# A change to a kernel

A Trainium2 kernel in raw Bass. Each change is traced through the code before it is run; then its result is given, and at the end why.

## The inputs

The reference program's inputs, by name, type and shape:

~~~text
x: float32 [32, 128, 2048]
cond_128: float32 [32, 128]
fside_S_0: float32 [128]
L0_cond_W0: float32 [128, 128]
L0_cond_b0: float32 [128]
L0_cond_W1: float32 [128, 128]
L0_cond_b1: float32 [128]
L0_cond_W2: float32 [128, 8]
L0_cond_b2: float32 [8]
L0_cond_weight: float32 [8, 128, 128, 1]
L0_cond_bias_k: float32 [8, 128]
L0_ffn_W: float32 [2048, 2048]
L0_ffn_bias: float32 [2048]
L0_ffn_A: float32 [16, 16, 2048]
L0_ffn_Bf: float32 [16, 2048, 16]
L0_ffn_coeffs: float32 [16]
L0_ffn_scales: float32 [16]
L1_cond_weight: float32 [128, 32, 9]
L1_cond_c_weight: float32 [128, 128]
L1_ffn_up: float32 [16, 128, 512]
L1_ffn_down: float32 [16, 512, 128]
L1_ffn_perm: int32 [2048]
~~~

## The kernel

This version passes the check below. Parts that the changes do not touch are left out, as marked.

~~~python
import concourse.bass as bass
from concourse import mybir
from contextlib import ExitStack
F32 = mybir.dt.float32
F32R = mybir.dt.float32r
I32 = mybir.dt.int32
ALU = mybir.AluOpType
ACT = mybir.ActivationFunctionType
AX = mybir.AxisListType
P = 128
NB, C, L = 32, 128, 2048
DC = L // P
HALF = L // 2
K = 8
ER = 256
KC = ER // P
G, GC, TAPS, S = 4, 32, 9, 4
Q = L // S
H, M = 16, 512
# ... lines 20 to 24 left out
def wait(eng, sem, value):
    if isinstance(value, int) and value <= 0:
        return
    eng.wait_ge(sem, value)
def fp32(ap):
    return ap.bitcast(F32)
QUADS = 32
ITEMS = 14
RING = 6
LAST = QUADS * ITEMS
HALVES = ((0, 0), (1, 1), (0, 1), (1, 0))
TILES = 32
R11, R12, R21, R22 = range(4)
T_B11, T_B21, T_T2, T_T1, T_T3, T_T4, T_B22 = range(7)
class Shared:
    def __init__(self, nc, ctx):
        def sb(name, shape, dt=F32):
            return ctx.enter_context(nc.sbuf_tensor(name, shape, dt))
        def sem(name):
            return ctx.enter_context(nc.semaphore(name))
        self.kern = sb("kern", [P, L])
        self.u_s = sb("u_s", [P, L + 4])
        self.x1_s = sb("x1_s", [P, 2, HALF])
        self.cbias = sb("cbias", [P, G, NB])
# ... lines 49 to 51 left out
        self.xp = [self.u_s[:, j * (Q + 2):(j + 1) * (Q + 2)] for j in range(3)]
        self.t_s = [self.u_s[:, 2 * (Q + 2) + j * RB:2 * (Q + 2) + (j + 1) * RB] for j in range(2)]
    def load_group(self, eng, x1_d, xp, j, b, g):
        for s in range(S):
            eng.dma_start(xp[s * GC:(s + 1) * GC, 1:Q + 1],
# ... lines 57 to 65 stand in the diff
    return 0 <= q < QUADS // 2
def batch(q, j):
    return 4 * (q % 8) + j
def turn(q, j):
    order = (0, 2, 1, 3) if q == 0 else (1, 3, 0, 2)
    return 4 * q + order.index(j)
# ... lines 72 to 78 stand in the diff
        def sem(name):
            return ctx.enter_context(nc.semaphore(name))
        kern = sh.kern
        tw_hi = [sb(f"tw_hi{k}", [P, 4, 512], F32R) for k in range(7)]
        tw_lo = [sb(f"tw_lo{k}", [P, 4, 512], F32R) for k in range(7)]
# ... lines 84 to 95 stand in the diff
        ring_hi = [sb(f"ring_hi{j}", [P, 4, P], F32R) for j in range(RING)]
        ring_lo = [sb(f"ring_lo{j}", [P, 4, P], F32R) for j in range(RING)]
# ... lines 98 to 119 stand in the diff
        r_s = [[r_early[:, p, :], late[:, p, :], late[:, 2 + p, :], r_early[:, 2 + p, :]] for p in range(2)]
        ps_u, ps_y = [ps_c[:, p, :] for p in range(2)], [ps_c[:, 2 + p, :] for p in range(2)]
        ring_raw = [[raw[2 * p][:, 0:512], raw[2 * p][:, 512:1024], raw[2 * p][:, 0:512], s1[:, p, :],
                     raw[2 * p + 1][:, 0:512], raw[2 * p + 1][:, 512:1024], raw[2 * p][:, 512:1024]] for p in range(2)]
        CW = G * 3 * P
        ctx_w_s, ctx_c_s, fs_s = kern[:, CW:CW + C], kern[:, CW + C:CW + C + NB], kern[:, CW + C + NB:CW + C + NB + G]
# ... lines 126 to 139 stand in the diff
        tw_in = [sem(f"tw_in{j}") for j in range(2)]
        mix_in, mix_out = sem("mix_in"), sem("mix_out")
        ctx_in, cw_zero, ctx_mm = sem("ctx_in"), sem("cw_zero"), sem("ctx_mm")
# ... lines 143 to 150 stand in the diff
        def x1_block(q, p, blk):
            n, sub = blk // 2, blk % 2
            return x1_d[batch(q, 2 * p + n), :, 2 * HALVES[sweep(q)][0] + sub, :]
        def mixes(q):
# ... lines 155 to 167 stand in the diff
                    if ITEMS * q + t >= first:
                        slot(q, t)
        @block.sync
        def _(sp):
            def load_a(c):
                dc, _ = chunk_of(2 * c)
                wait(sp, ahi_ready, c - 1)
                wait(sp, alo_ready, c - 1)
# ... lines 176 to 197 stand in the diff
            for n, (c, cols) in enumerate(pieces):
                sp.dma_start(b_s[c][:, cols], lora_b[c * P:(c + 1) * P, cols]).then_inc(b_in[n], 16)
# ... lines 200 to 203 left out
            load_a(1)
            for t in range(1, TILES):
# ... lines 206 to 226 stand in the diff
                if q == 16:
                    for jj in range(4):
                        sp.wait_ge(u_out[jj], 16 * QUADS // 2)
                sp.dma_start(raw[j], u_d[HALVES[sweep(q)][1], b, :, :]).then_inc(x_or_u_in[j], 16)
            def load_r(q, p, blk):
                sp.wait_ge(sh.r_out[p][blk], 16 * q)
                sp.dma_start(r_s[p][blk], x1_block(q, p, blk)).then_inc(r_in[p][blk], 16)
            def load_mix(q, i, c):
# ... lines 235 to 242 stand in the diff
                    sp.dma_start(mix[:, 2 * e:2 * e + 2, :], weff_d[oh, dc * P:(dc + 1) * P, :]
                                 .rearrange("p (b n) -> p b n", b=2)[:, :, c * 256:(c + 1) * 256]).then_inc(mix_in, 16)
            def slot(q, t):
                made, following = first_sweeps(q), first_sweeps(q + 1)
                if made and following and q % 8 == 7 and t == 3:
                    sp.wait_ge(r_set, 8 * (q + 1))
                    load_bias(1)
# ... lines 250 to 254 left out
                if following:
                    if t in (2, 3):
                        load_x(q + 1, 2 * (t - 2) + 1)
                    if t in (4, 5):
                        load_x(q + 1, 2 * (t - 4))
                elif q + 1 < QUADS:
# ... lines 261 to 263 left out
                        load_r(q + 1, t - 5, R11)
                    if t in (12, 13):
# ... lines 266 to 272 stand in the diff
                    if t == 4:
                        for p in range(2):
                            for blk in range(4):
                                sp.wait_ge(sh.r_out[p][blk], 16 * 25)
# ... lines 277 to 283 stand in the diff
                sp.wait_ge(sh.r_out[p][R22], 16 * QUADS)
        @block.tensor
        def _(pe):
            def lora(t):
# ... lines 288 to 290 left out
                wait(pe, tile_sum, t - 1)
                for kc in range(KC):
                    if t < 2:
                        pe.wait_ge(blo_ready, 2 * half + kc + 1)
                    for w, b in ((a_hi, b_hi), (a_hi, b_lo), (a_lo, b_hi)):
                        for n in range(2):
                            at = half * HALF + n * 512
                            mm = nc.tensor.matmul(acc[t % 2][:, n * 512:(n + 1) * 512], w[j][:, kc, :],
                                                  b[:, kc, at:at + 512],
                                                  start=(kc == 0 and w is a_hi and b is b_hi),
                                                  stop=(kc == KC - 1 and w is a_lo))
                mm.then_inc(tile_mm, 1)
# ... lines 303 to 312 stand in the diff
                                          agg[:, j, :], start=True, stop=True)
                mm.then_inc(u_mm, 1)
            def product(q, t):
                g, k, p = ITEMS * q + t, t // 2, t % 2
                pe.wait_ge(lo_ready, g + 1)
                if q % 8 == 0 and p == 0:
                    if q == 0:
                        pe.wait_ge(twlo_ready, 28)
                        pe.wait_ge(tile_sum, TILES)
                    else:
                        pe.wait_ge(twlo_ready, 28 + 4 * (7 * (q // 8 - 1) + k + 1))
                if k in (0, 2, 4, 5):
                    bank, first = ps_u[p], k == 0
                    wait(pe, u_read[p], 4 * q + (0, None, 1, None, 2, 3)[k])
                else:
                    bank, first = ps_y[p], k in (1, 3)
# ... lines 329 to 335 left out
            for t in range(TILES):
                lora(t)
                if t == 0:
                    pe.wait_ge(cond_in, 4 * 16)
                    nc.tensor.matmul(ps_h0, w0_s[:], cond_s[:], start=True, stop=True).then_inc(mlp_mm, 1)
                elif t == 1:
                    pe.wait_ge(mlp_in, 6 * 16)
                    pe.wait_ge(mlp_act, 1)
                    nc.tensor.matmul(ps_h1, w1_s[:], h0[:], start=True, stop=True).then_inc(mlp_mm, 1)
# ... lines 345 to 356 stand in the diff
                product(q, t)
                if q == 0 and t in (0, 1):
                    make_u(0, 2 * t + 1)
                if first_sweeps(q + 1) and t in (6, 7, 8, 9):
                    make_u(q + 1, (1, 3, 0, 2)[t - 6])
                if q == 19 and t == 0:
                    pe.wait_ge(ctx_in, 16 * 6)
                    pe.wait_ge(u_ready, 4 * QUADS // 2)
# ... lines 365 to 370 left out
        def source_ready(eng, q, k, p):
            if k in (0, 1, 5):
                j = 2 * p + (k == 5)
                if first_sweeps(q):
                    eng.wait_ge(u_ready, turn(q, j) + 1)
                else:
                    eng.wait_ge(x_or_u_in[j], 16 * (q + 1))
            else:
                eng.wait_ge(s_ready, 8 * q + {2: 4, 3: 0, 4: 2, 6: 6}[k] + p + 1)
        @block.scalar
        def _(act):
            act.dma_start(co_s[:], coeffs).then_inc(cond_in, 16)
            act.dma_start(sc_s[:], scales).then_inc(cond_in, 16)
            act.dma_start(cond_s[:], cond_t).then_inc(cond_in, 16)
            act.dma_start(w0_s[:], w0).then_inc(cond_in, 16)
            def split_b(n):
                c, cols = pieces[n]
                act.wait_ge(bsc_ready, n + 1)
                nc.scalar.activation(b_hi[:, c, cols], b_s[c][:, cols], ACT.Copy).then_inc(bhi_ready, 1)
            def split_a(c):
                act.wait_ge(a_in[c % 2], 16 * (c // 2) + 16)
# ... lines 392 to 412 stand in the diff
            act.wait_ge(mlp_in, 6 * 16)
            act.wait_ge(mlp_mm, 1)
            nc.scalar.activation(h0[:], ps_h0, ACT.Gelu, bias=b0_s[:]).then_inc(mlp_act, 1)
            split_a(1)
            act.wait_ge(mlp_mm, 2)
            nc.scalar.activation(h1[:], ps_h1, ACT.Gelu, bias=b1_s[:]).then_inc(mlp_act, 1)
            for c in range(DC):
                if c >= 1 and c + 1 < DC:
                    split_a(c + 1)
# ... lines 422 to 439 stand in the diff
                source_ready(act, q, k, p)
                wait(act, item_mm, g - RING + 1)
                if g < RING:
                    act.wait_ge(tile_mm, TILES)
                nc.scalar.activation(ring_hi[g % RING][:].rearrange("p a n -> p (a n)"), ring_raw[p][k],
                                     ACT.Copy).then_inc(hi_ready, 1)
            def store_r(q, p, blk):
# ... lines 447 to 452 left out
                act.dma_start(x1_block(q, p, blk), r_s[p][blk]).then_inc(sh.r_out[p][blk], 16)
            def store_u(q, j):
                act.wait_ge(u_ready, turn(q, j) + 1)
                act.dma_start(u_d[HALVES[sweep(q)][1], batch(q, j), :, :], raw[j]).then_inc(u_out[j], 16)
            def load_tw(n, k):
                oh, dh = HALVES[n]
# ... lines 459 to 466 left out
            def split_tw(n, k):
                act.wait_ge(tw_in[k % 2], 16 * ((3 if k % 2 else 4) * (n - 1) + k // 2 + 1))
                nc.scalar.activation(tw_hi[k][:], fp32(tw_lo[k][:]), ACT.Copy).then_inc(twhi_ready, 1)
            def store_mix(q, i, c):
                act.wait_ge(t_ready, 16 + 4 * (mix_count(q) + c + 1))
                act.dma_start(t_d[sweep(q), i, :, :, c * 256:(c + 1) * 256], mix[:]).then_inc(mix_out, 16)
            def slot(q, t):
# ... lines 474 to 488 left out
                for n in range(1, 4):
                    at = ITEMS * (q - 8 * n + 1) + t
# ... lines 491 to 498 left out
            quads(slot, -4)
            for p in range(2):
                store_r(QUADS - 1, p, R12)
        @block.gpsimd
        def _(pool):
# ... lines 504 to 518 stand in the diff
                nc.gpsimd.tensor_tensor(b12, b12, b11, ALU.subtract).then_inc(t_ready, 1)
# ... lines 520 to 522 left out
                pool.wait_ge(twlo_ready, 7 * i + 1)
# ... lines 524 to 526 left out
            def u_has_come(q, j):
                if first_sweeps(q):
                    pool.wait_ge(u_ready, turn(q, j) + 1)
                else:
                    pool.wait_ge(x_or_u_in[j], 16 * (q + 1))
            def u_is_stored(q, j):
                if first_sweeps(q):
                    pool.wait_ge(u_out[j], 16 * (q + 1))
            def sum1(q, p):
# ... lines 536 to 538 left out
                if q == 0:
                    pool.wait_ge(tile_mm, TILES)
                nc.gpsimd.tensor_tensor(s1[:, p, :], a21, a22, ALU.add).then_inc(s_ready, 1)
# ... lines 542 to 558 left out
            def residual(q, p, blk):
                if not first_sweeps(q):
                    return
                j, sub = 2 * p + blk // 2, blk % 2
                here = slice(sub * 512, (sub + 1) * 512)
                pool.wait_ge(x_or_u_in[j], 16 * (q + 1))
                pool.wait_ge(bias_in, 16 * (sweep(q) + 1))
# ... lines 566 to 573 stand in the diff
                pool.wait_ge(mix_in, 32 * (n + 1))
# ... lines 575 to 580 left out
                pool.wait_ge(t_ready, 16 + 4 * n + 3)
# ... lines 582 to 588 stand in the diff
                    pool.dma_start(ctx_c_s, cond_t).then_inc(ctx_in, 16)
                    for r in range(S):
                        pool.dma_start(fs_s[r * GC:(r + 1) * GC, :], fside).then_inc(ctx_in, 16)
                    pool.wait_ge(cw_zero, 1)
                    pool.wait_ge(u_mm, 4 * QUADS // 2)
                    nc.gpsimd.memset(sh.u_s[:, 0:1], 0.0).then_inc(sh.pad_ready, 1)
                    nc.gpsimd.memset(sh.u_s[:, Q + 1:Q + 3], 0.0).then_inc(sh.pad_ready, 1)
                    nc.gpsimd.memset(sh.u_s[:, 2 * Q + 3:2 * Q + 4], 0.0).then_inc(sh.pad_ready, 1)
                    return
                s = part - 1
                for tau in (-1, 0, 1):
# ... lines 600 to 604 left out
                    pool.dma_start(dst[:, :, off:off + n * GC],
                                   conv_w[:, :, kr * GC:(kr + n) * GC]).then_inc(sh.cw_in, 16)
            def slot(q, t):
# ... lines 608 to 630 left out
        def _(dve):
            dve.wait_ge(cond_in, 4 * 16)
            nc.vector.tensor_tensor(cs[:], co_s[:], sc_s[:], ALU.mult).then_inc(sm_step, 1)
            dve.wait_ge(sm_step, 1)
            def scale_b(n):
                c, cols = pieces[n]
                dve.wait_ge(b_in[n], 16)
                nc.vector.tensor_scalar(b_s[c][:, cols], b_s[c][:, cols], cs[:, c:c + 1], None,
                                        ALU.mult).then_inc(bsc_ready, 1)
            def split_b(n):
                c, cols = pieces[n]
                dve.wait_ge(bhi_ready, n + 1)
                nc.vector.tensor_tensor(b_lo[:, c, cols], b_s[c][:, cols], fp32(b_hi[:, c, cols]),
                                        ALU.subtract).then_inc(blo_ready, 1)
            def split_a(c):
                dve.wait_ge(ahi_ready, c + 1)
                wait(dve, tile_mm, 2 * c - 2)
                nc.vector.tensor_tensor(a_lo[c % 2][:], a_s[c % 2][:], fp32(a_hi[c % 2][:]),
# ... lines 649 to 658 stand in the diff
                nc.vector.tensor_tensor(tw_lo[k][:, i, :], source, fp32(tw_hi[k][:, i, :]),
                                        ALU.subtract).then_inc(twlo_ready, 1)
            def softmax():
                dve.wait_ge(mlp_in, 6 * 16)
                dve.wait_ge(mlp_mm, 3)
                nc.vector.tensor_tensor(logits[:], ps_lg, b2_s[:], ALU.add).then_inc(sm_step, 1)
                dve.wait_ge(sm_step, 2)
                nc.vector.reduce_max(peak[:], logits[:], AX.X).then_inc(sm_step, 1)
                dve.wait_ge(sm_step, 3)
                nc.vector.tensor_scalar(logits[:], logits[:], peak[:], None, ALU.subtract).then_inc(sm_step, 1)
                dve.wait_ge(mlp_act, 3)
                nc.vector.reduce_sum(total[:], expo[:], AX.X).then_inc(sm_step, 1)
# ... lines 671 to 697 stand in the diff
                nc.vector.tensor_tensor(raw[j].rearrange("p (c o) -> p c o", o=P),
                                        ps_v[:, n % 2, :].rearrange("p (c o) -> p c o", o=P),
                                        bc[:, j, :].unsqueeze(1).to_broadcast([P, 8, P]), ALU.add).then_inc(u_ready, 1)
# ... lines 701 to 710 left out
            for c in range(DC):
# ... lines 712 to 731 stand in the diff
                q, t = divmod(g, ITEMS)
# ... lines 733 to 738 left out
            def take(g):
# ... lines 740 to 745 left out
                if k in (0, 2, 3, 5):
                    if first_sweeps(q):
                        dve.wait_ge(r_set, residuals(q, p, blk))
# ... lines 749 to 754 left out
                nc.vector.tensor_tensor(r_s[p][blk], bank, r_s[p][blk], ALU.add).then_inc((u_read if on_u else y_read)[p], 1)
            def split_tw(n, k, part):
                dve.wait_ge(twhi_ready, 28 + 7 * (n - 1) + k + 1)
                nc.vector.tensor_tensor(tw_lo[k][:, part, :], fp32(tw_lo[k][:, part, :]), fp32(tw_hi[k][:, part, :]),
                                        ALU.subtract).then_inc(twlo_ready, 1)
            def slot(q, t):
# ... lines 761 to 765 left out
                if ITEMS * q + t + 4 < LAST:
# ... lines 767 to 776 stand in the diff
                        for part in range(2):
                            split_tw(n, at // 2, 2 * (at % 2) + part)
                if q == 20 and t == 0:
                    dve.wait_ge(ctx_mm, 1)
                    nc.vector.tensor_tensor(sh.cbias[:], ps_v[:, 0, 0:G * NB].rearrange("p (g b) -> p g b", g=G),
                                            fs_s.unsqueeze(2).to_broadcast([P, G, NB]), ALU.add)
            quads(slot, -4)
            take(LAST - 1)
def layer1_block(nc, sh, x1_d, up, down, perm, ident, z_d, y_d, out):
    with ExitStack() as ctx:
        def sb(name, shape, dt=F32):
            return ctx.enter_context(nc.sbuf_tensor(name, shape, dt))
        def sem(name):
            return ctx.enter_context(nc.semaphore(name))
# ... lines 791 to 802 left out
        x1_s = [rear[:, 2 + j, :].rearrange("p (s q) -> p s q", s=S) for j in range(2)]
# ... lines 804 to 806 left out
        id_s = sb("id_s", [P, P])
# ... lines 808 to 835 left out
        stage = [sh.kern[:, j * M:(j + 1) * M] for j in range(4)]
# ... lines 837 to 914 left out
        def before(k, h, n=1):
# ... lines 916 to 919 left out
        def _(sp):
            sp.dma_start(id_s[:], ident).then_inc(small_in, 16)
# ... lines 922 to 927 left out
            def load_final(k, h, parity):
# ... lines 929 to 942 left out
                sp.dma_start(x1_s[j], x1_d[b, :, :, c * P:(c + 1) * P]).then_inc(x1_in[j], 16)
            def load_last_x1(v):
                b, c = last_unit(v)
                if v == 0:
                    for j in range(2):
                        sp.wait_ge(z_out[j], 64 * (NB // 2))
# ... lines 949 to 951 left out
                sp.dma_start(last_x1[v], x1_d[b, :, :, c * P:(c + 1) * P]).then_inc(last_x1_in[v], 16)
# ... lines 953 to 1056 left out
        def _(pe):
# ... lines 1058 to 1077 left out
            def conv(k, h):
# ... lines 1079 to 1084 left out
                acc = ps_conv[pair_of(k, h)]
# ... lines 1086 to 1133 left out
        def _(act):
            def split_kernel(g):
                here = slice(3 * g * P, 3 * (g + 1) * P)
                nc.scalar.activation(cw_hi[:].rearrange("p a b -> p (a b)")[:, here], cw_stage[:, here],
                                     ACT.Copy).then_inc(wsplit_hi, 1)
            def split_weights(n):
                act.wait_ge(w_in[n % 4], 16 * (n // 4 + 1))
                nc.scalar.activation(chunks[n][0], stage[n % 4], ACT.Copy).then_inc(wsplit_hi, 1)
            def split_x(k, h):
                u, j, _, _ = conv_unit(k, h)
                act.wait_ge(xp_in[xp_of(k, h)], 64 * xp_loads(k, h))
                if isinstance(k, int) and u == 2:
                    act.wait_ge(sh.pad_ready, 7)
                wait(act, conv_done, u - 1 if paired(k, h) else u)
                nc.scalar.activation(xp_pair[pair_of(k, h)][0], xp[xp_of(k, h)], ACT.Copy).then_inc(xhi_ready, 1)
            def split_t(k, h):
                s, j = H * k + h, h % 2
                act.wait_ge(t_in[j], 16 * (H // 2 * k + h // 2 + 1))
                wait(act, up_done, t_users(k, h))
                if isinstance(k, int) and s == STEPS - LEAD + 1:
                    act.wait_ge(conv_done, STEPS)
                nc.scalar.activation(t_pair(k, h)[0], t_s[j], ACT.Copy).then_inc(thi_ready, 1)
            act.wait_ge(sh.cw_in, 16 * 12)
            split_kernel(0)
            act.wait_ge(sh.pad_ready, 3)
# ... lines 1159 to 1161 left out
            def gelu(k, h, mc):
# ... lines 1163 to 1166 left out
                if by_scalar(k, h, mc):
                    act.wait_ge(gelu_done, MC * s + mc + 1)
                    act.wait_ge(down_done, MC * (s - 1) + mc + 1)
                    nc.scalar.activation(g_hi[:, mc, :], g_s[:, mc, :], ACT.Copy).then_inc(ghi_scalar, 1)
            def step(k, h, parity):
# ... lines 1172 to 1193 left out
                if exists(k, h, 0):
# ... lines 1195 to 1197 left out
                    nc.scalar.activation(y_s[j][:], ps_y[:, 0, :], ACT.Copy).then_inc(y_ready, 1)
# ... lines 1199 to 1208 left out
        def _(dve):
            def split_kernel(g):
                here = slice(3 * g * P, 3 * (g + 1) * P)
# ... lines 1212 to 1226 left out
            def split_t(k, h):
                s, j = H * k + h, h % 2
                dve.wait_ge(thi_ready, s + 1)
                wait(dve, up_done, t_users(k, h))
                if isinstance(k, int) and s == STEPS - LEAD + 1:
                    dve.wait_ge(conv_done, STEPS)
                hi, lo = t_pair(k, h)
                nc.vector.tensor_tensor(lo, t_s[j], fp32(hi), ALU.subtract).then_inc(tlo_ready, 1)
            def take_z(k, h):
                u, j, b, g = conv_unit(k, h)
                dve.wait_ge(zt_done, u + 1)
                if isinstance(k, int) and u == 0:
                    for p in range(2):
                        for blk in range(4):
                            dve.wait_ge(sh.r_out[p][blk], 16 * QUADS)
# ... lines 1242 to 1249 left out
            def take_final(k, h):
# ... lines 1251 to 1255 left out
                nc.vector.tensor_tensor(o_s[j].rearrange("p (q s) -> p q s", s=S),
                                        ps_f[:, 0, :].rearrange("p (q s) -> p q s", s=S),
                                        x1_s[j].rearrange("p s q -> p q s"), ALU.add).then_inc(o_ready, 1)
# ... lines 1259 to 1298 left out
            for v in range(H):
# ... lines 1300 to 1304 left out
                nc.vector.tensor_tensor(last_sum[v % 4].rearrange("p (q s) -> p q s", s=S),
                                        last_ps[v % 2].rearrange("p (q s) -> p q s", s=S),
                                        last_x1[v].rearrange("p s q -> p q s"), ALU.add).then_inc(last_o, 1)
def build(nc, x, cond_t, fside, w0, b0, w1, b1, w2, b2, cond_w, bias_k, w_t, bias, lora_a, lora_b, coeffs, scales,
# ... lines 1309 to 1315 stand in the diff
    x1_d = scratch("x1_d", [NB, C, S, Q])
    z_d = [scratch(f"z_d{j}", [L, RB]) for j in range(2)]
    y_d = [scratch(f"y_d{j}", [L, RB]) for j in range(2)]
# ... lines 1319 to 1325 stand in the diff
    import concourse.bacc as bacc
    from concourse.bass_utils import run_bass_kernel_spmd
    def v(name):
        return np.asarray(inputs[name])
    def by_phase(a):
        return a.reshape(*a.shape[:-1], Q, S).swapaxes(-1, -2).reshape(a.shape)
    def by_partition(a):
        return a.reshape(KC, P).T
    def repeat_rank(a):
        return np.broadcast_to(a[:, None], (16, 16)).reshape(ER)
    arrays = {
        "x": by_phase(v("x")),
        "cond_t": v("cond_128").T,
        "fside": v("fside_S_0").reshape(G, GC).T,
# ... lines 1340 to 1346 stand in the diff
        "lora_a": by_phase(v("L0_ffn_A").reshape(ER, L)),
        "lora_b": by_phase(v("L0_ffn_Bf").transpose(0, 2, 1).reshape(ER, L)),
        "coeffs": by_partition(repeat_rank(v("L0_ffn_coeffs"))),
        "scales": by_partition(repeat_rank(v("L0_ffn_scales"))),
        "conv_w": v("L1_cond_weight").reshape(G, GC, GC, TAPS)[..., ::-1].transpose(2, 0, 3, 1).reshape(GC, G, TAPS * GC),
        "ctx_w": v("L1_cond_c_weight").T,
        "up": v("L1_ffn_up").transpose(1, 0, 2),
        "down": v("L1_ffn_down").reshape(H, MC, P, P).transpose(2, 0, 1, 3).reshape(P, H, MC * P),
        "perm": v("L1_ffn_perm").reshape(H, P).T,
# ... lines 1356 to 1367 left out
~~~

## The check

Each version is built for the chip and then run in the instruction-level simulator with its race detector on. The run must end, and the outputs must be finite and agree with the reference within bounds. A version can fail by a data race, a semaphore race, a deadlock, NaN or inf, wrong values, a read of memory that it has not written, or a refusal by the build. The simulator fills memory that was never written with NaN and refuses most reads of bytes that still belong to an earlier tile. The race detector takes semaphore waits and drains, with what follows from them, as order. Queue order serves between TensorE's matmuls and transposes, except in the row-tile case below; on another engine it does not order a compute instruction's write after an earlier compute instruction's read, whatever the distance. It also counts as data races, when nothing orders them, two engines on one PSUM bank and 32-partition quadrant, reads included; two matmuls from different row tiles of one tiling mode into one bank and quadrant; and two Pool instructions in which different Q7 cores both read or both write the same 16 partitions, the cores being counted from each operand's start partition. A wait on an engine's compute instruction covers its earlier compute instructions. Most reads of SBUF or PSUM bytes last written under another tensor's name are refused, padding included.

## Change 1, to the kernel above

~~~diff
--- before.py
+++ after.py
@@ -57,9 +57,13 @@
                           x1_d[b, g * GC:(g + 1) * GC, s, :]).then_inc(self.xp_in[j], 16)
 def chunk_of(tile):
     group, w = divmod(tile, 4)
-    return 8 * (group // 4) + group % 4 + 4 * (w // 2), w % 2
+    return 8 * (group % 2) + group // 2 + 4 * (w // 2), w % 2
 def resident(tile):
-    return tile < TILES // 2 and tile % 2 == 0
+    return tile % 8 in (0, 2)
+def room(tile):
+    return tile if tile < 6 else (6 + (tile - 6) % 10) % 10 if (tile - 6) % 10 < 4 else (tile - 6) % 10 - 4
+def turns(tile):
+    return sum(room(t) == room(tile) for t in range(tile + 1))
 def sweep(q):
     return q // 8
 def first_sweeps(q):
@@ -72,7 +76,7 @@
 def residuals(q, p, blk):
     return 8 * q + ((R11, 0), (R11, 1), (R22, 0), (R22, 1), (R21, 0), (R21, 1), (R12, 0), (R12, 1)).index((blk, p)) + 1
 def layer0_block(nc, sh, x, cond_w, bias_k, cond_t, w0, b0, w1, b1, w2, b2, w_t, bias, lora_a, lora_b, coeffs, scales,
-                 conv_w, ctx_w, fside, att_d, aggb_d, weff_d, t_d, u_d, x1_d):
+                 conv_w, ctx_w, fside, ident, aggb_d, aggw_d, weff_d, t_d, u_d, x1_d):
     with ExitStack() as ctx:
         def sb(name, shape, dt=F32, into=ctx):
             return into.enter_context(nc.sbuf_tensor(name, shape, dt))
@@ -84,12 +88,18 @@
         x_n2 = sb("x_n2", [P, 2, HALF])
         raw_n1, raw_n2 = sb("raw_n1", [P, 2, HALF]), sb("raw_n2", [P, 2, HALF])
         agg, bc = sb("agg", [P, 4, P]), sb("bc", [P, 4, P])
-        att_s = sb("att_s", [P, NB * K])
+        w2_s, b0_s, b1_s, b2_s = sb("w2_s", [P, K]), sb("b0_s", [P, 1]), sb("b1_s", [P, 1]), sb("b2_s", [NB, K])
+        logits, expo = sb("logits", [NB, K]), sb("expo", [NB, K])
+        peak, total, inverse = sb("peak", [NB, 1]), sb("total", [NB, 1]), sb("inverse", [NB, 1])
+        co_s, sc_s, cs = sb("co_s", [P, KC]), sb("sc_s", [P, KC]), sb("cs", [P, KC])
+        bk_s, aggb_s = sb("bk_s", [K, P]), sb("aggb_s", [NB, P])
         opening = ExitStack()
         b_hi, b_lo = sb("b_hi", [P, KC, L], F32R, opening), sb("b_lo", [P, KC, L], F32R, opening)
         a_hi = [sb(f"a_hi{j}", [P, KC, P], F32R, opening) for j in range(2)]
         a_lo = [sb(f"a_lo{j}", [P, KC, P], F32R, opening) for j in range(2)]
         a_s = [sb(f"a_s{j}", [P, KC, P], F32, opening) for j in range(2)]
+        att16, id_s, mask, bd = (sb("att16", [NB, 16, K], F32, opening), sb("id0_s", [NB, NB], F32, opening),
+                                 sb("mask", [P, 4], F32, opening), sb("bd", [P, NB, 4], F32, opening))
         cond_s, w0_s, w1_s = sb("cond_s", [P, NB], F32, opening), sb("w0_s", [P, P], F32, opening), sb("w1_s", [P, P], F32, opening)
         h0, h1 = sb("h0", [P, NB], F32, opening), sb("h1", [P, NB], F32, opening)
         opening.close()
@@ -98,22 +108,19 @@
         r_early = sb("r_early", [P, 4, 512])
         s1 = sb("s1", [P, 2, 512])
         mix = sb("mix", [P, 4, 256])
-        sb("left_over", [P, 16])
-        w2_s, b0_s, b1_s, b2_s = sb("w2_s", [P, K]), sb("b0_s", [P, 1]), sb("b1_s", [P, 1]), sb("b2_s", [NB, K])
-        logits, expo, att = sb("logits", [NB, K]), sb("expo", [NB, K]), sb("att", [NB, K])
-        peak, total, inverse = sb("peak", [NB, 1]), sb("total", [NB, 1]), sb("inverse", [NB, 1])
-        co_s, sc_s, cs = sb("co_s", [P, KC]), sb("sc_s", [P, KC]), sb("cs", [P, KC])
-        att_t, bk_s, aggb_s = sb("att_t", [K, NB]), sb("bk_s", [K, P]), sb("aggb_s", [NB, P])
         ps_v = ctx.enter_context(nc.psum_tensor("ps_v", [P, 2, HALF], F32))
         ps_c = ctx.enter_context(nc.psum_tensor("ps_c0", [P, 4, 512], F32))
-        experts = kern[:, 0:HALF].rearrange("p (k o) -> p k o", k=K)
+        experts = kern[:, 0:HALF]
+        aggw_stage = [agg[:].rearrange("p j o -> p (j o)"), bc[:].rearrange("p j o -> p (j o)"), kern[:, 0:512], kern[:, 512:HALF]]
         bias_s = kern[:, HALF:L]
         tmp = [kern[:, HALF + j * 512:HALF + (j + 1) * 512] for j in range(2)]
         b_s = [sh.u_s[:, 0:L], raw_n1[:].rearrange("p a n -> p (a n)")]
-        wt = [sh.x1_s[:, 0, :], sh.x1_s[:, 1, :], x_n2[:, 0, :], x_n2[:, 1, :], raw_n2[:, 0, :], raw_n2[:, 1, :]]
+        wt = [sh.x1_s[:, 0, :], sh.x1_s[:, 1, :], x_n2[:, 0, :], x_n2[:, 1, :], raw_n2[:, 0, :], raw_n2[:, 1, :],
+              sh.u_s[:, 0:HALF], sh.u_s[:, HALF:L], raw_n1[:, 0, :], raw_n1[:, 1, :]]
         acc = [ps_c[:, 2 * j:2 * j + 2, :].rearrange("p a n -> p (a n)") for j in range(2)]
         ps_h0, ps_h1 = ps_v[:, 0, 0:NB], ps_v[:, 0, P:P + NB]
-        ps_lg, ps_b = ps_v[0:NB, 1, 0:K], ps_v[0:NB, 1, P:2 * P]
+        ps_lg, ps_b, ps_att = ps_v[0:NB, 1, 0:K], ps_v[0:NB, 0, 0:P], ps_v[:, 1, P:P + NB]
+        ps_w = [ps_v[:, n // 2, n % 2 * 512:(n % 2 + 1) * 512] for n in range(4)]
         x_s = [sh.u_s[:, 0:HALF], x_n2[:, 0, :], sh.u_s[:, HALF:L], x_n2[:, 1, :]]
         raw = [raw_n1[:, 0, :], raw_n2[:, 0, :], raw_n1[:, 1, :], raw_n2[:, 1, :]]
         late = sh.x1_s[:].rearrange("p a (b n) -> p (a b) n", n=512)
@@ -126,14 +133,14 @@
         cond_in, mlp_in, const_in = sem("cond_in"), sem("mlp_in"), sem("const_in")
         b_in = [sem(f"b_in{n}") for n in range(2 * KC)]
         a_in = [sem(f"a_in{j}") for j in range(2)]
-        wt_in, wt_out = [sem(f"wt_in{j}") for j in range(6)], [sem(f"wt_out{j}") for j in range(6)]
+        wt_in, wt_out = [sem(f"wt_in{j}") for j in range(10)], [sem(f"wt_out{j}") for j in range(10)]
         mlp_mm, mlp_act, sm_step = sem("mlp_mm"), sem("mlp_act"), sem("sm_step")
-        att_out, aggb_out = sem("att_out"), sem("aggb_out")
+        aggw_mm, aggw_ready, aggw_out, aggb_out = sem("aggw_mm"), sem("aggw_ready"), sem("aggw_out"), sem("aggb_out")
         bsc_ready, bhi_ready, blo_ready = sem("bsc_ready"), sem("bhi_ready"), sem("blo_ready")
         ahi_ready, alo_ready, tile_mm, tile_sum = sem("ahi_ready"), sem("alo_ready"), sem("tile_mm"), sem("tile_sum")
         t_ready, twhi_ready, twlo_ready = sem("t_ready"), sem("twhi_ready"), sem("twlo_ready")
-        x_or_u_in, bc_in, u_out = ([sem(f"{n}{j}") for j in range(4)] for n in ("x_or_u_in", "bc_in", "u_out"))
-        bias_in, r_set, agg_step, u_mm, u_ready = sem("bias_in"), sem("r_set"), sem("agg_step"), sem("u_mm"), sem("u_ready")
+        x_or_u_in, agg_in, u_out = ([sem(f"{n}{j}") for j in range(4)] for n in ("x_or_u_in", "agg_in", "u_out"))
+        bias_in, r_set, u_mm, u_ready = sem("bias_in"), sem("r_set"), sem("u_mm"), sem("u_ready")
         s_ready, hi_ready, lo_ready, item_mm = sem("s_ready"), sem("hi_ready"), sem("lo_ready"), sem("item_mm")
         u_read, y_read = [sem(f"u_read{p}") for p in range(2)], [sem(f"y_read{p}") for p in range(2)]
         r_in = [[sem(f"r_in{p}{blk}") for blk in range(4)] for p in range(2)]
@@ -143,8 +150,16 @@
         block = ctx.enter_context(nc.Block())
         a_v = lora_a.rearrange("(c p) d -> p c d", p=P)
         pieces = [(c, slice(half * HALF, (half + 1) * HALF)) for half in range(2) for c in range(KC)]
-        def stored(slot, before):
-            return sum(t % 6 == slot and not resident(t) for t in range(before))
+        def stored(place, before=TILES):
+            return sum(room(t) == place and not resident(t) for t in range(before))
+        def room_free(eng, place, before=TILES):
+            users = [t for t in range(before) if room(t) == place]
+            if place >= 6 and not users:
+                eng.wait_ge(blo_ready, 2 * KC)
+            elif users and resident(users[-1]):
+                eng.wait_ge(twlo_ready, 7 * (users[-1] // 8 + 1))
+            elif users:
+                eng.wait_ge(wt_out[place], 16 * stored(place, before))
         def half_cols(q):
             at = HALVES[sweep(q)][0] * HALF
             return slice(at, at + HALF)
@@ -155,13 +170,6 @@
             return ((q % 8 - 1, 0), (q % 8 - 1, 1)) if 1 <= q % 8 <= 4 and q < 24 else ()
         def mix_count(q):
             return 8 * sweep(q) + 2 * (q % 8 - 1)
-        def agg_target(q, t):
-            if q == 0 and t < 6:
-                return 1, (0, 6, 12, 17, 22, 27)[t], (6, 12, 17, 22, 27, 32)[t]
-            if t >= 11:
-                return q + 2, 3 * (t - 11), 3 * (t - 10)
-            at = (9, 13, 17, 21, 25, 29, 32)
-            return (q + 1, at[t], at[t + 1]) if t < 6 else (q, 0, 0)
         def quads(slot, first=0):
             for q in range(-1, QUADS):
                 for t in range(ITEMS):
@@ -176,22 +184,19 @@
                 sp.dma_start(a_s[c % 2][:], a_v[:, :, dc * P:(dc + 1) * P]).then_inc(a_in[c % 2], 16)
             def load_tile(t):
                 dc, oh = chunk_of(t)
-                slot = t % 6
-                if t >= 6:
-                    if resident(t - 6):
-                        wait(sp, twlo_ready, 7 * ((t - 6) // 4 + 1))
-                    else:
-                        wait(sp, wt_out[slot], 16 * stored(slot, t))
-                sp.dma_start(wt[slot], w_t[dc * P:(dc + 1) * P, oh * HALF:(oh + 1) * HALF]).then_inc(wt_in[slot], 16)
+                room_free(sp, room(t), t)
+                sp.dma_start(wt[room(t)], w_t[dc * P:(dc + 1) * P, oh * HALF:(oh + 1) * HALF]).then_inc(wt_in[room(t)], 16)
             def load_x(q, j):
                 b = batch(q, j)
                 wait(sp, u_mm, turn(q - 1, j) + 1 if q else 0)
                 if q:
                     sp.wait_ge(r_set, residuals(q - 1, j // 2, (R12, R21)[j % 2]))
                 sp.dma_start(x_s[j], x[b, :, half_cols(q)]).then_inc(x_or_u_in[j], 16)
-            def load_bc(q, j):
+            def load_agg(q, j):
+                b = batch(q, j)
                 wait(sp, u_ready, turn(q - 1, j) + 1 if q else 0)
-                sp.dma_start(bc[:, j, :], aggb_d[batch(q, j):batch(q, j) + 1, :].to_broadcast([P, P])).then_inc(bc_in[j], 16)
+                sp.dma_start(agg[:, j, :], aggw_d[b * 4:(b + 1) * 4, :].rearrange("g (i o) -> (g i) o", o=P)).then_inc(agg_in[j], 16)
+                sp.dma_start(bc[:, j, :], aggb_d[b:b + 1, :].to_broadcast([P, P])).then_inc(agg_in[j], 16)
             def load_bias(half):
                 sp.dma_start(bias_s, bias.rearrange("(a n) -> a n", a=1)[:, half * HALF:(half + 1) * HALF]
                              .to_broadcast([P, HALF])).then_inc(bias_in, 16)
@@ -206,21 +211,14 @@
                 load_tile(t)
                 if t % 2 == 1 and t // 2 + 2 < DC:
                     load_a(t // 2 + 2)
-                if t == 22:
-                    wait(sp, twlo_ready, 28)
-                    load_bias(0)
-                if t == 24:
-                    sp.wait_ge(blo_ready, 2 * KC)
-                    load_x(0, 0)
-                    load_x(0, 2)
-                if t == 26:
-                    sp.wait_ge(aggb_out, 16)
-                    for j in range(4):
-                        load_bc(0, j)
-            sp.wait_ge(wt_out[2], 16 * stored(2, TILES))
-            load_x(0, 1)
-            sp.wait_ge(wt_out[3], 16 * stored(3, TILES))
-            load_x(0, 3)
+            sp.wait_ge(aggb_out, 16)
+            sp.wait_ge(aggw_out, 16 * 8)
+            for j in (0, 2, 1, 3):
+                room_free(sp, (6, 2, 7, 3)[j])
+                load_x(0, j)
+                load_agg(0, j)
+            sp.wait_ge(twlo_ready, 28)
+            load_bias(0)
             def load_raw(q, j):
                 b = batch(q, j)
                 sp.wait_ge(lo_ready, ITEMS * (q - 1) + (11 if j % 2 else 13) + j // 2)
@@ -235,8 +233,8 @@
                 oh, dh = HALVES[sweep(q) + 1]
                 n = mix_count(q) + c
                 if n == 0:
-                    for slot in range(6):
-                        sp.wait_ge(wt_out[slot], 16 * stored(slot, TILES))
+                    for place in range(10):
+                        sp.wait_ge(wt_out[place], 16 * stored(place))
                 wait(sp, mix_out, 16 * n)
                 for e in range(2):
                     dc = 8 * dh + i + 4 * e
@@ -266,7 +264,7 @@
                         load_r(q + 1, t - 12, R22)
                 if t == 13 and first_sweeps(q + 2):
                     for j in (1, 3, 0, 2):
-                        load_bc(q + 2, j)
+                        load_agg(q + 2, j)
                 if mixes(q) and t in (0, 7):
                     load_mix(q, *mixes(q)[t // 7])
                 if q == 25 and t in (4, 5):
@@ -277,7 +275,7 @@
                         sp.wait_ge(sh.pad_ready, 3)
                     sh.load_group(sp, x1_d, sh.xp[t - 4], t - 4, 0, t - 4)
             for j in (1, 3, 0, 2):
-                load_bc(1, j)
+                load_agg(1, j)
             quads(slot)
             for p in range(2):
                 sp.wait_ge(sh.r_out[p][R11], 16 * QUADS)
@@ -303,10 +301,7 @@
             def make_u(q, j):
                 n = turn(q, j)
                 pe.wait_ge(x_or_u_in[j], 16 * (q + 1))
-                if q == 0:
-                    pe.wait_ge(agg_step, 32)
-                else:
-                    pe.wait_ge(agg_step, 32 * q + (15, 16, 31, 32)[n % 4])
+                pe.wait_ge(agg_in[j], 32 * (q + 1))
                 wait(pe, u_ready, n - 1)
                 for dc in range(8):
                     mm = nc.tensor.matmul(ps_v[:, n % 2, dc * P:(dc + 1) * P], x_s[j][:, dc * P:(dc + 1) * P],
@@ -345,12 +340,26 @@
                 elif t == 2:
                     pe.wait_ge(mlp_act, 2)
                     nc.tensor.matmul(ps_lg, h1[:], w2_s[:], start=True, stop=True).then_inc(mlp_mm, 1)
-                elif t == 16:
-                    pe.wait_ge(mlp_in, 7 * 16)
-                    pe.wait_ge(sm_step, 2)
-                    nc.tensor.matmul(ps_b, att_t[:], bk_s[:], start=True, stop=True).then_inc(mlp_mm, 1)
-                elif t == 30:
-                    pe.wait_ge(mlp_act, 4)
+                elif t == 4:
+                    pe.wait_ge(const_in, 6 * 16)
+                    pe.wait_ge(sm_step, 7)
+                    nc.tensor.matmul(ps_att, att16[:].rearrange("b n k -> b (n k)"), id_s[:],
+                                     start=True, stop=True).then_inc(mlp_mm, 1)
+                elif t == 6:
+                    pe.wait_ge(sm_step, 8)
+                    nc.tensor.matmul(ps_b, bd[0:K, :, 0], bk_s[:], start=True, stop=True).then_inc(mlp_mm, 1)
+                elif t in (8, 14):
+                    if t == 8:
+                        pe.wait_ge(mlp_act, 4)
+                    for c in range(4):
+                        if t == 14:
+                            pe.wait_ge(aggw_ready, c + 1)
+                        here = slice(32 * c, 32 * (c + 1))
+                        nc.tensor.matmul(ps_w[c], bd[here].rearrange("p b g -> p (b g)"),
+                                         experts[here, t // 14 * 512:(t // 14 + 1) * 512],
+                                         start=True, stop=True).then_inc(aggw_mm, 1)
+                elif t == TILES - 1:
+                    pe.wait_ge(aggw_ready, 8)
                     make_u(0, 0)
                     make_u(0, 2)
             def slot(q, t):
@@ -392,21 +401,28 @@
                 wait(act, tile_mm, 2 * c - 2)
                 nc.scalar.activation(a_hi[c % 2][:], a_s[c % 2][:], ACT.Copy).then_inc(ahi_ready, 1)
             def split_t(i, k, n):
-                b1, b2 = wt[4 * i % 6], wt[(4 * i + 2) % 6]
+                b1, b2 = wt[room(8 * i)], wt[room(8 * i + 2)]
                 source = {T_B11: b1[:, 0:512], T_B21: b2[:, 0:512], T_B22: b2[:, 512:1024], T_T3: tmp[0],
                           T_T1: b1[:, 512:1024], T_T2: tmp[1], T_T4: b1[:, 0:512]}[k]
                 if k == T_B11:
-                    act.wait_ge(tile_sum, 4 * i + 1)
+                    act.wait_ge(tile_sum, 8 * i + 1)
                 elif k in (T_B21, T_B22):
-                    act.wait_ge(tile_sum, 4 * i + 3)
+                    act.wait_ge(tile_sum, 8 * i + 3)
                 else:
                     act.wait_ge(t_ready, 4 * i + {T_T3: 1, T_T1: 2, T_T2: 3, T_T4: 4}[k])
                 nc.scalar.activation(tw_hi[k][:, i, :], source, ACT.Copy).then_inc(twhi_ready, 1)
+            def mix_weights(n, stage, earlier):
+                act.wait_ge(aggw_mm, max(n + 1, 4 * (n // 4 + 1)))
+                wait(act, aggw_out, 16 * earlier)
+                nc.scalar.activation(aggw_stage[stage], ps_w[n % 4], ACT.Copy).then_inc(aggw_ready, 1)
+                act.wait_ge(aggw_ready, n + 1)
+                at = n % 4 * HALF + n // 4 * 512
+                act.dma_start(aggw_d[:, at:at + 512], aggw_stage[stage]).then_inc(aggw_out, 16)
             def store_tile(t):
                 if not resident(t):
                     dc, oh = chunk_of(t)
                     act.wait_ge(tile_sum, t + 1)
-                    act.dma_start(weff_d[oh, dc * P:(dc + 1) * P, :], wt[t % 6]).then_inc(wt_out[t % 6], 16)
+                    act.dma_start(weff_d[oh, dc * P:(dc + 1) * P, :], wt[room(t)]).then_inc(wt_out[room(t)], 16)
             split_a(0)
             for n in range(2 * KC):
                 split_b(n)
@@ -422,18 +438,18 @@
                 if c == 1:
                     act.wait_ge(sm_step, 4)
                     nc.scalar.activation(expo[:], logits[:], ACT.Exp).then_inc(mlp_act, 1)
-                    act.wait_ge(sm_step, 7)
-                    act.dma_start(att_d, att[:]).then_inc(att_out, 16)
-                if c < DC // 2:
-                    for k in ((T_B11,), (T_B21, T_B22, T_T3, T_T1, T_T2, T_T4))[c % 2]:
-                        split_t(c // 2, k, 0)
+                for k in ((T_B11,), (T_B21, T_B22), (T_T3, T_T1), (T_T2, T_T4))[c % 4]:
+                    split_t(c // 4, k, 0)
                 store_tile(2 * c)
                 store_tile(2 * c + 1)
-                if c == 9:
-                    act.wait_ge(mlp_mm, 4)
+                if c == 4:
+                    act.wait_ge(mlp_mm, 5)
                     nc.scalar.activation(aggb_s[:], ps_b, ACT.Copy).then_inc(mlp_act, 1)
                     act.wait_ge(mlp_act, 4)
                     act.dma_start(aggb_d, aggb_s[:]).then_inc(aggb_out, 16)
+                for n, stage, earlier in {5: ((0, 0, 0), (1, 1, 0)), 6: ((2, 2, 0),), 7: ((3, 0, 3),), 8: ((4, 1, 0), (5, 2, 0)),
+                                          9: ((6, 3, 0),), 10: ((7, 0, 6),)}.get(c, ()):
+                    mix_weights(n, stage, earlier)
             def split(g):
                 q, t = divmod(g, ITEMS)
                 k, p = t // 2, t % 2
@@ -504,15 +520,14 @@
             for dst, src in ((b0_s, b0.rearrange("(p a) -> p a", a=1)), (w1_s, w1), (b1_s, b1.rearrange("(p a) -> p a", a=1)),
                              (w2_s, w2), (b2_s, b2.rearrange("(a k) -> a k", a=1).to_broadcast([NB, K])), (bk_s, bias_k)):
                 pool.dma_start(dst[:], src).then_inc(mlp_in, 16)
+            pool.dma_start(id_s[:], ident[0:NB, 0:NB]).then_inc(const_in, 16)
+            for c in range(4):
+                pool.dma_start(mask[32 * c:32 * (c + 1), :], ident[0:4, 0:4].unsqueeze(1).to_broadcast([4, K, 4])).then_inc(const_in, 16)
             pool.dma_start(experts, cond_w).then_inc(const_in, 16)
-            pool.wait_ge(att_out, 16)
-            pool.dma_start(att_s[:], att_d.rearrange("b k -> (b k)").rearrange("(a n) -> a n", a=1)
-                           .to_broadcast([P, NB * K])).then_inc(const_in, 16)
-            pool.dma_start(att_t[:], att_d.rearrange("b k -> k b"), allow_slow_non_contiguous=True).then_inc(mlp_in, 16)
             def make_t(i):
-                b1, b2 = wt[4 * i % 6], wt[(4 * i + 2) % 6]
+                b1, b2 = wt[room(8 * i)], wt[room(8 * i + 2)]
                 b11, b12, b21, b22 = b1[:, 0:512], b1[:, 512:1024], b2[:, 0:512], b2[:, 512:1024]
-                pool.wait_ge(tile_sum, 4 * i + 3)
+                pool.wait_ge(tile_sum, 8 * i + 3)
                 wait(pool, twlo_ready, 7 * i)
                 nc.gpsimd.tensor_tensor(tmp[0], b22, b12, ALU.subtract).then_inc(t_ready, 1)
                 pool.wait_ge(t_ready, 4 * i + 1)
@@ -566,8 +581,8 @@
                 wait(pool, sh.r_out[p][blk], 16 * q)
                 if q == 0:
                     pool.wait_ge(tile_mm, TILES)
-                    pool.wait_ge(wt_out[0], 16 * stored(0, TILES))
-                    pool.wait_ge(wt_out[1], 16 * stored(1, TILES))
+                    room_free(pool, 0)
+                    room_free(pool, 1)
                 nc.gpsimd.tensor_tensor(r_s[p][blk], x_s[j][:, here], bias_s[:, here], ALU.add).then_inc(r_set, 1)
             def mix_piece(q, c):
                 n = mix_count(q) + c
@@ -582,7 +597,6 @@
                 nc.gpsimd.tensor_tensor(b21, b21, b22, ALU.subtract).then_inc(t_ready, 1)
             def prepare_layer1(part):
                 if part == 0:
-                    pool.wait_ge(agg_step, 32 * QUADS // 2)
                     pool.wait_ge(r_set, 8 * QUADS // 2)
                     nc.gpsimd.memset(kern[:, 0:CW], 0.0).then_inc(cw_zero, 1)
                     pool.dma_start(ctx_w_s, ctx_w).then_inc(ctx_in, 16)
@@ -649,10 +663,10 @@
                                         ALU.subtract).then_inc(alo_ready, 1)
             def add(t):
                 dve.wait_ge(tile_mm, t + 1)
-                dve.wait_ge(wt_in[t % 6], 16 * (t // 6 + 1))
-                nc.vector.tensor_tensor(wt[t % 6], acc[t % 2], wt[t % 6], ALU.add).then_inc(tile_sum, 1)
+                dve.wait_ge(wt_in[room(t)], 16 * turns(t))
+                nc.vector.tensor_tensor(wt[room(t)], acc[t % 2], wt[room(t)], ALU.add).then_inc(tile_sum, 1)
             def split_t(i, k, n):
-                b1, b2 = wt[4 * i % 6], wt[(4 * i + 2) % 6]
+                b1, b2 = wt[room(8 * i)], wt[room(8 * i + 2)]
                 source = {T_B11: b1[:, 0:512], T_B21: b2[:, 0:512], T_B22: b2[:, 512:1024], T_T3: tmp[0],
                           T_T1: b1[:, 512:1024], T_T2: tmp[1], T_T4: b1[:, 0:512]}[k]
                 dve.wait_ge(twhi_ready, 7 * i + n + 1)
@@ -671,27 +685,19 @@
                 dve.wait_ge(sm_step, 5)
                 nc.vector.reciprocal(inverse[:], total[:]).then_inc(sm_step, 1)
                 dve.wait_ge(sm_step, 6)
-                nc.vector.tensor_scalar(att[:], expo[:], inverse[:], None, ALU.mult).then_inc(sm_step, 1)
-            def mix_weights(q, e):
-                j, k = ((1, 3), (0, 2))[e // 16][e % 2], e % 16 // 2
-                w = att_s[:, K * batch(q, j) + k:K * batch(q, j) + k + 1]
-                if k == 0:
-                    wait(dve, u_mm, turn(q - 1, j) + 1 if q else 0)
-                    op = nc.vector.tensor_scalar(agg[:, j, :], experts[:, 0, :], w, None, ALU.mult)
-                else:
-                    dve.wait_ge(agg_step, 32 * q + e - 1)
-                    op = nc.vector.scalar_tensor_tensor(out=agg[:, j, :], in0=experts[:, k, :], scalar=w,
-                                                        in1=agg[:, j, :], op0=ALU.mult, op1=ALU.add)
-                op.then_inc(agg_step, 1)
+                nc.vector.tensor_scalar(att16[:], expo[:].unsqueeze(1).to_broadcast([NB, 16, K]), inverse[:], None,
+                                        ALU.mult).then_inc(sm_step, 1)
+            def spread_att():
+                dve.wait_ge(const_in, 6 * 16)
+                dve.wait_ge(mlp_mm, 4)
+                nc.vector.tensor_tensor(bd[:], ps_att.unsqueeze(2).to_broadcast([P, NB, 4]),
+                                        mask[:].unsqueeze(1).to_broadcast([P, NB, 4]), ALU.mult).then_inc(sm_step, 1)
             def take_u(q, j):
                 n = turn(q, j)
                 dve.wait_ge(u_mm, n + 1)
-                dve.wait_ge(bc_in[j], 16 * (q + 1))
+                dve.wait_ge(agg_in[j], 32 * (q + 1))
                 if q == 0:
-                    if j % 2:
-                        dve.wait_ge(wt_out[4 + j // 2], 16 * stored(4 + j // 2, TILES))
-                    else:
-                        dve.wait_ge(blo_ready, 2 * KC)
+                    room_free(dve, (8, 4, 9, 5)[j])
                 else:
                     dve.wait_ge(lo_ready, ITEMS * (q - 1) + (11 if j % 2 else 13) + j // 2)
                     dve.wait_ge(u_out[j], 16 * q)
@@ -712,20 +718,17 @@
                 if c >= 1 and c + 1 < DC:
                     split_a(c + 1)
                 add(2 * c)
+                if c % 4 == 2:
+                    split_t(c // 4, T_B22, 2)
+                elif c % 4 == 3:
+                    split_t(c // 4, T_T2, 5)
                 add(2 * c + 1)
                 if c == 1:
                     softmax()
-                if c < DC // 2:
-                    if c % 2 == 0:
-                        split_t(c // 2, T_B11, 0)
-                    else:
-                        for n, k in enumerate((T_B21, T_B22, T_T3, T_T1, T_T2, T_T4)):
-                            split_t(c // 2, k, n + 1)
-                if c in (9, 10, 11, 12):
-                    if c == 9:
-                        dve.wait_ge(const_in, 32)
-                    for e in range(8 * (c - 9), 8 * (c - 8)):
-                        mix_weights(0, e)
+                if c == 2:
+                    spread_att()
+                for n, k in (((0, T_B11),), ((1, T_B21),), ((3, T_T3), (4, T_T1)), ((6, T_T4),))[c % 4]:
+                    split_t(c // 4, k, n)
             take_u(0, 0)
             take_u(0, 2)
             def split(g):
@@ -767,10 +770,6 @@
                     split(ITEMS * q + t + 4)
                 if q >= 0 and first_sweeps(q + 1) and t in (7, 8, 9, 10):
                     take_u(q + 1, (1, 3, 0, 2)[t - 7])
-                if q >= 0:
-                    quad, first, last = agg_target(q, t)
-                    for e in range(first, last if first_sweeps(quad) else first):
-                        mix_weights(quad, e)
                 for n in range(1, 4):
                     at = ITEMS * (q - 8 * n + 1) + t - 7
                     if 0 <= at < 14:
@@ -1309,7 +1308,7 @@
           conv_w, ctx_w, up, down, perm, ident, out):
     def scratch(name, shape):
         return nc.dram_tensor(name, shape, F32, kind="Internal").ap()
-    att_d, aggb_d = scratch("att_d", [NB, K]), scratch("aggb_d", [NB, P])
+    aggb_d, aggw_d = scratch("aggb_d", [NB, P]), scratch("aggw_d", [P, 4 * HALF])
     weff_d = scratch("weff_d", [2, L, HALF])
     t_d = scratch("t_d", [3, 4, P, 4, 512])
     u_d = scratch("u_d", [2, NB, P, HALF])
@@ -1319,7 +1318,7 @@
     with ExitStack() as ctx:
         sh = Shared(nc, ctx)
         layer0_block(nc, sh, x, cond_w, bias_k, cond_t, w0, b0, w1, b1, w2, b2, w_t, bias, lora_a, lora_b, coeffs, scales,
-                     conv_w, ctx_w, fside, att_d, aggb_d, weff_d, t_d, u_d, x1_d)
+                     conv_w, ctx_w, fside, ident, aggb_d, aggw_d, weff_d, t_d, u_d, x1_d)
         layer1_block(nc, sh, x1_d, up, down, perm, ident, z_d, y_d, out)
 def kernel(**inputs):
     import numpy as np
@@ -1340,7 +1339,7 @@
         "w0": v("L0_cond_W0"), "b0": v("L0_cond_b0"),
         "w1": v("L0_cond_W1"), "b1": v("L0_cond_b1"),
         "w2": v("L0_cond_W2"), "b2": v("L0_cond_b2"),
-        "cond_w": v("L0_cond_weight")[..., 0].transpose(2, 0, 1),
+        "cond_w": v("L0_cond_weight")[..., 0].swapaxes(1, 2).reshape(K, 4, 4, HALF).transpose(2, 1, 0, 3).reshape(P, HALF),
         "bias_k": v("L0_cond_bias_k"),
         "w_t": by_phase(by_phase(v("L0_ffn_W")).T),
         "bias": by_phase(v("L0_ffn_bias")),
~~~

### Trace

1. The diff in order:
 - `chunk_of`, `resident`, `room`, `turns`: tile order, kept tiles, ten staging rooms.
 - Signature: `ident`, `aggw_d` replace `att_d`.
 - SBUF: small tensors move ahead of `opening`; `att_s`, `left_over`, `att`, `att_t` go; `att16`, `id_s`, `mask`, `bd` join `opening`.
 - Views: `experts`, `aggw_stage`, ten `wt`, `ps_b` moved, `ps_att`, `ps_w`.
 - Semaphores: `aggw_mm`, `aggw_ready`, `aggw_out`, `agg_in`; `att_out`, `agg_step`, `bc_in` go.
 - `stored`, `room_free`; `agg_target` removed.
 - SP: `load_tile`, `load_agg`, the opening's order.
 - PE: `make_u` waits `agg_in`; new matmuls at t = 4, 6, 8, 14, 31.
 - ACT: `split_t`, `mix_weights`, `store_tile`, the aggb copy at c = 4.
 - Pool: constants by DMA, `make_t`, `residual`, `prepare_layer1`.
 - DVE: `add`, `split_t`, `att16`, `spread_att`, `take_u`; vector mixing removed.
 - Build and host: scratch tensors and the `cond_w` layout.

2. Rooms. For t = 0..5 `room` is t; t = 6 gives 6, t = 9 gives 9, t = 10 gives 0, t = 15 gives 5, t = 31 gives 1, so room is t % 10. `turns(10)` is 2, and `add` waits `16 * turns(t)`, the count of loads into that room. Resident tiles are 8i and 8i+2: 0, 2, 8, 10, 16, 18, 24, 26. `chunk_of(8)` has group 2, giving chunk 1, and `chunk_of(10)` gives chunk 5, both half 0. That is the (i, i+4) pair that `split_t` wants.

3. Are rooms refilled too soon? Tile 10 goes to room 0, last used by resident tile 0, and waits `twlo_ready` 7. Tile 20 follows tile 10 and waits 7 * (10//8 + 1) = 14. Tile 28 follows tile 18 and waits 21. Tile 11 waits `wt_out[1]` 16. Rooms 6 to 9 overlay `b_s`, and tiles 6 to 9 wait `blo_ready` 2*KC = 4, after the last reader of `b_s`. Closed by `room_free`.

4. Can the split order satisfy tile 10's wait? On DVE, i = 0 gives T_B11 at c = 0, T_B21 at c = 1, T_B22, T_T3, T_T1 at c = 2, and T_T2, T_T4 at c = 3. That makes seven after tiles 0 to 7, all loaded before tile 10. ACT uses the same order over c % 4. Closed.

5. Space. `opening` holds 32768 (b) + 6144 (a) + 1168 (new) + 1408 (cond, w0, w1, h0, h1) = 41488 bytes. The later tensors in that place hold 24576 + 8192 + 4096 + 4096 = 40960. `att_s` frees 1024, and `left_over`, `att` and `att_t` also go, so the peak does not grow.

6. Mixing algebra. `att16` puts att[b,k] in column 8n+k; with the identity, `ps_att[8n+k, b]` is att[b,k]. `mask[32c+8g+k, g']` is 1 where g = g'. The product over 32 partitions gives row 4b+g, columns of block c, and the host's `transpose(2, 1, 0, 3)` puts (c, g, k) on the partitions. `load_agg` folds rows 4b..4b+3 to (g i), o. The values agree. The mask DMA pairs a [32, 4] destination with a [4, 8, 4] source; element counts and order match, and the Trainium skill does not say whether the builder accepts this.

7. PSUM. Do row tiles collide? `ps_att` (row tile 0) and `ps_w[2]` (row tile 64) share bank 2. Between them DVE's `spread_att` waits `mlp_mm` 4 and gives `sm_step` 8, and PE waits `sm_step` 8 at t = 6. The order is there. `ps_w[c]` uses four banks, with the same row tile at both passes. `ps_b` in bank 0 follows `ps_h0` and `ps_h1`, read before `mlp_act` 2, which PE awaited at t = 2.

8. First new PE waits. At t = 4 PE needs `const_in` 96: one identity, four masks and experts make six. It also needs `sm_step` 7, given at the end of DVE's c = 1, after `add(3)`, which needs only `lora(3)`. At t = 6 `sm_step` 8 comes from DVE's c = 2 after `add(5)`, and lora(5) is done by then. Both can be met.

9. PE at t = 8. The order is `lora(t)`, then `if t == 8: pe.wait_ge(mlp_act, 4)`. At this point `tile_mm` is 9, and `lora(9)` stands behind the wait. Which instruction gives `mlp_act` 4? h0 gives 1, h1 gives 2 and Exp gives 3 (DVE awaits 3 before it sums `expo`). The fourth is the `aggb_s` copy, now under `if c == 4` on ACT.

10. What stands before that copy on ACT? In the same trip, c = 4:
 `store_tile(2 * c)`
 `store_tile(2 * c + 1)`
 `if c == 4:` `act.wait_ge(mlp_mm, 5)` and the copy.
 Tile 8 is resident, since 8 % 8 = 0, so its call does nothing. Tile 9 has 9 % 8 = 1, not resident, so the call does `act.wait_ge(tile_sum, t + 1)`, that is 10.

11. Can `tile_sum` reach 10? Only `add` increments it among the printed lines. `add(9)` begins `dve.wait_ge(tile_mm, t + 1)`, that is 10, and the tenth `tile_mm` is the last matmul of `lora(9)`. PE cannot reach it before `mlp_act` 4. So PE waits for ACT's copy, ACT for DVE's tenth sum, and DVE for PE's `lora(9)`: a cycle. No increment is early or optional; `mm.then_inc(tile_mm, 1)` comes once per tile.

12. Does an unseen line break the cycle? The PE loop prints `lora(t)` first, and ACT's trip for c = 4 is printed whole from `split_a(c + 1)` to `mix_weights`. A fifth source of `mlp_act` would contradict Exp's place as third and the copy's own `act.wait_ge(mlp_act, 4)`. The old code put the copy at c = 9, behind tile 19, with PE waiting at t = 30; that distance is gone.

13. The second pass has the same shape. At t = 14 PE waits `aggw_ready` up to 4. The fourth is `mix_weights(3, 0, 3)` on ACT at c = 7, after `store_tile(15)`, which waits `tile_sum` 16 and so `lora(15)`. That would stop as well had the first not.

14. Remaining places. `load_agg` gives `agg_in[j]` two DMAs, awaited as 32 * (q + 1) by both users. `aggw_out` 3 and 6 guard reuse of `aggw_stage` 0, each being every DMA issued so far, so no partial count passes. These close.

15. Ranking. The cycle at PE's t = 8 is certain on every schedule and met before any output. The one at t = 14 lies behind it. The mask DMA's shapes leave a small chance of refusal. The forecast is a hang: PE at `mlp_act` 4, ACT at `tile_sum` 10, DVE at `tile_mm` 10.

Verdict before the run: it deadlocks (chance of passing: 3 in 100).

### Result

The version deadlocked.

~~~text
DeadlockException: Deadlock detected!
simulate(): machine quiescent with 21 timeline(s) still parked — deadlock:
  Core 0: ACT waits for DVE, DVE waits for PE, PE waits for ACT.
  The program has branches, so an instruction said to be still to come may never run.
  Core 0: ACT is stuck at I-8609 (DMACopy, kernel.py:425): tile_sum (Sem156) is 9 and must be >= 10. DVE I-12615 (TensorTensor, kernel.py:667) would add 1, but comes 1 instruction after I-12614, where DVE is stuck; 22 more instructions would add to it.
  Core 0: DVE is stuck at I-12614 (EventSemaphore, just before kernel.py:667): tile_mm (Sem155) is 9 and must be >= 10. PE I-1202 (Matmult, kernel.py:296) would add 1, but comes 16 instructions after I-1185, where PE is stuck; 22 more instructions would add to it.
  Core 0: PE is stuck at I-1185 (Matmult, kernel.py:358): mlp_act (Sem144) is 3 and must be >= 4. ACT I-8611 (Activation, kernel.py:447) would add 1, but comes 1 instruction after I-8609, where ACT is stuck.
  Core 0: SP is stuck at I-99 (EventSemaphore, just before kernel.py:184): ahi_ready (Sem153) is 6 and must be >= 7. ACT I-8616 (Activation, kernel.py:402) would add 1, but comes 4 instructions after I-8609, where ACT is stuck
~~~

## Why change 1 failed

Another version passed the same check. Against the failing version (the hunks that bear on the fault; 8 others are left out):

~~~diff
--- before.py
+++ after.py
@@ -348,15 +346,15 @@
                 elif t == 6:
                     pe.wait_ge(sm_step, 8)
                     nc.tensor.matmul(ps_b, bd[0:K, :, 0], bk_s[:], start=True, stop=True).then_inc(mlp_mm, 1)
-                elif t in (8, 14):
-                    if t == 8:
+                elif t in (11, 19):
+                    if t == 11:
                         pe.wait_ge(mlp_act, 4)
                     for c in range(4):
-                        if t == 14:
+                        if t == 19:
                             pe.wait_ge(aggw_ready, c + 1)
                         here = slice(32 * c, 32 * (c + 1))
                         nc.tensor.matmul(ps_w[c], bd[here].rearrange("p b g -> p (b g)"),
-                                         experts[here, t // 14 * 512:(t // 14 + 1) * 512],
+                                         experts[here, t // 19 * 512:(t // 19 + 1) * 512],
                                          start=True, stop=True).then_inc(aggw_mm, 1)
                 elif t == TILES - 1:
                     pe.wait_ge(aggw_ready, 8)
@@ -447,8 +445,8 @@
                     nc.scalar.activation(aggb_s[:], ps_b, ACT.Copy).then_inc(mlp_act, 1)
                     act.wait_ge(mlp_act, 4)
                     act.dma_start(aggb_d, aggb_s[:]).then_inc(aggb_out, 16)
-                for n, stage, earlier in {5: ((0, 0, 0), (1, 1, 0)), 6: ((2, 2, 0),), 7: ((3, 0, 3),), 8: ((4, 1, 0), (5, 2, 0)),
-                                          9: ((6, 3, 0),), 10: ((7, 0, 6),)}.get(c, ()):
+                for n, stage, earlier in {6: ((0, 0, 0), (1, 1, 0)), 7: ((2, 2, 0),), 8: ((3, 0, 3),), 10: ((4, 1, 0), (5, 2, 0)),
+                                          11: ((6, 3, 0),), 12: ((7, 0, 7),)}.get(c, ()):
                     mix_weights(n, stage, earlier)
             def split(g):
                 q, t = divmod(g, ITEMS)
~~~

PE runs in program order `lora(t)` and then, at `if t == 8:`, `pe.wait_ge(mlp_act, 4)`. The fourth `mlp_act` is the `aggb_s` copy, moved to `if c == 4` on ACT. In that trip it stands behind `store_tile(2 * c + 1)`, that is tile 9. Since 9 % 8 = 1, tile 9 is not resident, so ACT does `act.wait_ge(tile_sum, t + 1)`, 10. DVE's `add(9)` waits `tile_mm` 10, which only `lora(9)` gives, and that is behind PE's wait. The message shows exactly these counts: `tile_sum` 9, `tile_mm` 9, `mlp_act` 3. SP's wait on `ahi_ready` 7 is a consequence, not part of the cycle.

In the kernel before the change the copy stood at `c == 9`, after tile 19, while PE waited at `t == 30`.

The repair's `elif t in (11, 19)` and `if t == 11` cure it: `lora(9)` is issued before the wait, so ACT gets past tile 9.

The rule comes from the code: a wait holds everything after it on its queue, and the awaited increment must not need any of that. A chip would hang too, since these are real semaphore waits; the Trainium skill's page Debugging Trainium Hangs names unsatisfiable semaphore waits as a cause. That was not run.

The trace in hindsight. The forecast was right. Steps 9 to 11 decided it, with the counts the message prints. Step 14 is false in "each being every DMA issued so far": at n = 7 the DMAs of n = 0 to 6, seven, have been issued, while the wait is for 6. All seven add to `aggw_out`, so 96 of 112 could be met while the n = 3 store from stage 0 is unfinished. That fault was not run, and the repair's `(7, 0, 7)` removes it. Step 13's second cycle, not run, is gone from the passing version: `t == 19` with the fourth `aggw_ready` at c = 8, behind tile 17. The run settles the doubt of steps 6 and 15: the build took the mask DMA.

To carry over. When an engine's wait or the work that feeds it is moved to another loop trip, list what stands before the awaited increment on its own queue and check that none of it needs a later trip of the waiter; and when a shared DMA semaphore guards a buffer, count all the DMAs issued by then.
